# A change to a kernel

A Trainium2 kernel in Tile for eight cores. Each change is traced through the code before it is run; then its result is given, and at the end why.

## The inputs

From the reference program:

~~~python
kernel_name = 'mk_xattn_ffn_d1_seqx_r4_ec5ece'
~~~

The reference program's inputs, by name, type and shape, before any split over the cores:

~~~text
x: bfloat16 [8, 512, 256]
ctx_1024: bfloat16 [8, 1601, 256]
L0_xattn_Wq: bfloat16 [256, 256]
L0_xattn_bq: bfloat16 [256]
L0_xattn_Wk: bfloat16 [256, 256]
L0_xattn_bk: bfloat16 [256]
L0_xattn_Wv: bfloat16 [256, 256]
L0_xattn_bv: bfloat16 [256]
L0_xattn_Wo: bfloat16 [256, 256]
L0_xattn_bo: bfloat16 [256]
L0_ffn_w_gate: bfloat16 [704, 256]
L0_ffn_w_up: bfloat16 [704, 256]
L0_ffn_w_down: bfloat16 [256, 704]
~~~

## The kernel

This version passes the check below.

~~~python
from contextlib import ExitStack
import concourse.bass as bass
from concourse import mybir
from concourse.masks import make_identity
F32 = mybir.dt.float32
BF = mybir.dt.bfloat16
I32 = mybir.dt.int32
ALU = mybir.AluOpType
ACTF = mybir.ActivationFunctionType
AX = mybir.AxisListType
ALL = ("core_a", "core_b", "hbm")
B, S, D, SK, H, HD, FI = 8, 512, 256, 1601, 16, 16, 704
NT = 13
HORD = (0, 2, 4, 6, 1, 3, 5, 7)
GROUPS = [list(range(8))]
BIG = float(2**22)
SAFE = 60.0
SHRINK = 1.0 + 2.0**-20
def input_shard_spec():
    return {
        "x": (ALL, None, None),
        "ctx_1024": (ALL, None, None),
        "L0_ffn_w_gate": (ALL, None),
        "L0_ffn_w_up": (ALL, None),
        "L0_ffn_w_down": (ALL, None),
    }
def kernel(tc, ins, outs):
    nc = tc.nc
    with tc.sbuf_pool(name="const", bufs=1) as cp, tc.sbuf_pool(
        name="work", bufs=3
    ) as wp, tc.sbuf_pool(name="single", bufs=1) as lp, tc.sbuf_pool(name="pt", bufs=5) as ptp, tc.psum_pool(
        name="psA", bufs=1
    ) as psA:
        _kernel(tc, nc, ins, outs, cp, lp, wp, ptp, psA)
def _kernel(tc, nc, ins, outs, cp, lp, wp, ptp, psA):
    x_d, ctx_d, out_d = ins["x"], ins["ctx_1024"], outs[0]
    ET = mybir.EngineType
    every = {ET.PE, ET.Activation, ET.DVE, ET.Pool}
    es = ExitStack()
    es.enter_context(tc.manual_schedule(engines=every))
    V, A, G, T = nc.vector, nc.scalar, nc.gpsimd, nc.tensor
    xs = cp.tile([128, 4, D], BF, name="xs")
    xsrc = x_d[0].rearrange("(t p) d -> p t d", p=128)
    wnat = {k: cp.tile([128, 2, D], BF, name="n" + k) for k in ("Wq", "Wk", "Wv", "Wo")}
    cx = cp.tile([128, 12, D], BF, name="cx")
    cxl = cp.tile([65, D], BF, name="cxl")
    csrc = ctx_d[0, 0:1536].rearrange("(p t) d -> p t d", t=12)
    bcol = cp.tile([128, 4, 2], BF, name="bcol")
    bo_b = cp.tile([128, D], BF, name="bo_b")
    wsh = cp.tile([88, 54, 16], BF, name="wsh")
    wshf = wsh[:].rearrange("p n c -> p (n c)")
    def wload(eng, k):
        eng.dma_start(out=wnat[k][:], in_=ins["L0_xattn_" + k][:, :].rearrange("(b p) d -> p b d", p=128))
    def bload(i, k):
        nc.sync.dma_start(
            out=bcol[:, i], in_=ins["L0_xattn_" + k][:].rearrange("(b p) -> p b", p=128), allow_slow_non_contiguous=True
        )
    nc.sync.dma_start(out=xs[:, 0:2], in_=xsrc[:, 0:2])
    wload(A, "Wk")
    nc.sync.dma_start(out=cx[:, 0:4], in_=csrc[:, 0:4])
    wload(nc.sync, "Wq")
    bload(0, "bq")
    bload(1, "bk")
    wload(nc.sync, "Wv")
    nc.sync.dma_start(out=cx[:, 4:8], in_=csrc[:, 4:8])
    nc.sync.dma_start(out=cx[:, 8:12], in_=csrc[:, 8:12])
    nc.sync.dma_start(out=cxl[:], in_=ctx_d[0, 1536:1601])
    nc.sync.dma_start(out=xs[:, 2:4], in_=xsrc[:, 2:4])
    for i, k in enumerate(("w_gate", "w_up")):
        nc.sync.dma_start(out=wshf[:, i * 256 : i * 256 + 256], in_=ins["L0_ffn_" + k][:, :])
    for i in range(2):
        nc.sync.dma_start(out=wshf[32 * i : 32 * i + 32, 512:864], in_=ins["L0_ffn_w_down"][:, 352 * i : 352 * i + 352])
    wload(nc.sync, "Wo")
    bload(2, "bv")
    nc.sync.dma_start(out=bo_b[:], in_=ins["L0_xattn_bo"][:].unsqueeze(0).to_broadcast([128, D]))
    warm = cp.tile([128, 1], F32, name="warm")
    mhalf = cp.tile([128, 4], F32, name="mhalf")
    G.memset(mhalf[:], -0.5)
    pows = cp.tile([128, 2], F32, name="pows")
    G.memset(wsh[64:88, 32:54], 0.0)
    G.memset(pows[:, 0:1], -0.5)
    G.memset(pows[:, 1:2], 0.5)
    A.activation(out=warm[:], in_=mhalf[:, 0:1], func=ACTF.Exp)
    ident = cp.tile([128, 128], BF, name="ident")
    make_identity(nc, ident[:])
    pi = cp.tile([128, 1], I32, name="pi")
    G.iota(pi[:], pattern=[[0, 1]], base=0, channel_multiplier=1)
    vaug = cp.tile([128, NT, H, HD + 1], BF, name="vaug")
    hi = lp.tile([128, 8], I32, name="hi")
    G.iota(hi[:], pattern=[[1, 8]], base=0, channel_multiplier=0)
    bones = cp.tile([128, 8], BF, name="bones")
    hp = lp.tile([128, 1], I32, name="hp")
    hpf = lp.tile([128, 1], F32, name="hpf")
    hif = lp.tile([128, 8], F32, name="hif")
    V.tensor_scalar(out=hp[:], in0=pi[:], scalar1=4, scalar2=None, op0=ALU.logical_shift_right)
    V.tensor_scalar(out=pi[:], in0=pi[:], scalar1=16, scalar2=4, op0=ALU.bitwise_and, op1=ALU.logical_shift_right)
    msk = cp.tile([128, 2], F32, name="msk")
    V.tensor_copy(out=msk[:, 1:2], in_=pi[:])
    V.tensor_scalar(out=msk[:, 0:1], in0=msk[:, 1:2], scalar1=-1.0, scalar2=1.0, op0=ALU.mult, op1=ALU.add)
    bcf = cp.tile([128, 2, 2], F32, name="bcf")
    bqm = cp.tile([128, 2, 2], F32, name="bqm")
    def rstd(mv, n):
        ve = wp.tile([128, 2], F32, name="ve", tag="ve")
        r = wp.tile([128, 2], F32, name="rs", tag="rs")
        G.tensor_scalar(out=ve[:, :n], in0=mv[:, :n, 1], scalar1=1e-5, scalar2=1.0, op0=ALU.add, op1=ALU.mult)
        G.tensor_tensor(out=r[:, :n], in0=ve[:, :n], in1=mhalf[:, :n], op=ALU.pow)
        return r
    xn = cp.tile([128, 4, D], BF, name="xn")
    def ln1(t0):
        st = wp.tile([128, 2, 6], F32, name="st", tag="st")
        mv = wp.tile([128, 2, 2], F32, name="mv", tag="mv")
        for t in range(2):
            V.bn_stats(out=st[:, t], in_=xs[:, t0 + t])
        for t in range(2):
            V.bn_aggr(out=mv[:, t], in_=st[:, t])
        r1 = rstd(mv, 2)
        yield
        for t in range(2):
            V.tensor_scalar(
                out=xn[:, t0 + t], in0=xs[:, t0 + t], scalar1=mv[:, t, 0:1], scalar2=r1[:, t : t + 1], op0=ALU.subtract, op1=ALU.mult
            )
    def act_copy(out, in_):
        A.activation(out=out, in_=in_, func=ACTF.Copy)
    def dve_copy(out, in_):
        V.tensor_copy(out=out, in_=in_)
    wT = {k: cp.tile([128, 2, D], BF, name="T" + k) for k in wnat}
    xnT = cp.tile([128, 2, S], BF, name="xnT")
    qz = cp.tile([128, 2, 2, S], BF, name="qz")
    cT = cp.tile([128, 2, SK], BF, name="cT")
    kT = cp.tile([128, 2, SK], BF, name="kT")
    mstack = ExitStack()
    mpool = None
    def m_tile(shape, dt, name):
        return mpool.tile(shape, dt, name=name, tag="m")
    def wtrans(k, pt, copy):
        ps = pt([128, 2, 256], BF, "wtp")
        for ki in range(2):
            for ob in range(2):
                T.transpose(out=ps[:, ki, ob * 128 : ob * 128 + 128], in_=wnat[k][:, ob, ki * 128 : ki * 128 + 128], identity=ident[:])
        copy(wT[k][:], ps[:])
    def xtrans(t0, pt, copy):
        ps = pt([128, 2, 256], BF, "xtp")
        for ki in range(2):
            for t in range(2):
                T.transpose(out=ps[:, ki, t * 128 : t * 128 + 128], in_=xn[:, t0 + t, ki * 128 : ki * 128 + 128], identity=ident[:])
        copy(xnT[:, :, t0 * 128 : t0 * 128 + 256], ps[:])
    def qproj(b, q0, pt, split):
        ps = pt([128, 256], F32, "qps")
        for ki in range(2):
            T.matmul(ps[:], lhsT=wT["Wq"][:, ki, b * 128 : b * 128 + 128], rhs=xnT[:, ki, q0 : q0 + 256], start=ki == 0, stop=ki == 1)
        V.tensor_scalar(out=qz[:, b, 0, q0 : q0 + 256], in0=ps[:], scalar1=bcf[:, 0, b : b + 1], scalar2=msk[:, 0:1], op0=ALU.add, op1=ALU.mult)
        if split:
            A.activation(out=qz[:, b, 1, q0 : q0 + 256], in_=ps[:], func=ACTF.Identity, scale=msk[:, 1:2], bias=bqm[:, b, 1:2])
        else:
            V.tensor_scalar(out=qz[:, b, 1, q0 : q0 + 256], in0=ps[:], scalar1=bcf[:, 0, b : b + 1], scalar2=msk[:, 1:2], op0=ALU.add, op1=ALU.mult)
    def ctrans(t0, pt, copies):
        nj, m = (2, 128) if t0 < 12 else (1, 65)
        n = (nj - 1) * 128 + m
        ps = pt([128, 2, 256], BF, "ctp")
        for ki in range(2):
            for j in range(nj):
                src = cx[:, t0 + j] if t0 < 12 else cxl[:]
                T.transpose(out=ps[:, ki, j * 128 : j * 128 + m], in_=src[:, ki * 128 : ki * 128 + 128], identity=ident[:m, :m])
        o = t0 * 128
        if len(copies) == 1:
            copies[0](cT[:, :, o : o + n], ps[:, :, :n])
        else:
            for ki in range(2):
                copies[ki](cT[:, ki, o : o + n], ps[:, ki, :n])
    def kproj(t0, b, pt, act):
        n = 256 if t0 < 12 else 65
        o = t0 * 128
        ps = pt([128, 256], F32, "kps")
        for ki in range(2):
            T.matmul(ps[:, :n], lhsT=wT["Wk"][:, ki, b * 128 : b * 128 + 128], rhs=cT[:, ki, o : o + n], start=ki == 0, stop=ki == 1)
        if act:
            A.activation(out=kT[:, b, o : o + n], in_=ps[:, :n], func=ACTF.Identity, bias=bcf[:, 1, b : b + 1])
        else:
            V.tensor_scalar(out=kT[:, b, o : o + n], in0=ps[:, :n], scalar1=bcf[:, 1, b : b + 1], scalar2=None, op0=ALU.add)
    def vproj(t0, b, pt, copy):
        nj, m = (2, 128) if t0 < 12 else (1, 65)
        ps = pt([128, 2, 8, HD], F32, "vps")
        for j in range(nj):
            kk = (t0 + j) * 128
            for ki in range(2):
                T.matmul(
                    ps[:m, j], lhsT=cT[:, ki, kk : kk + m], rhs=wT["Wv"][:, ki, b * 128 : b * 128 + 128], start=ki == 0 and j == 0, stop=ki == 1, skip_group_check=True
                )
        copy(vaug[:m, t0 : t0 + nj, b * 8 : b * 8 + 8, :HD], ps[:m, :nj])
    with tc.psum_pool(name="psP", bufs=3) as psP, tc.psum_pool(name="psR", bufs=3) as psR:
        def p_tile(shape, dt, name):
            return psP.tile(shape, dt, name=name, tag="p")
        def r_tile(shape, dt, name):
            return psR.tile(shape, dt, name=name, tag="r")
        def a_tile(shape, dt, name):
            return psA.tile(shape, dt, name=name, tag="acc")
        ln = ln1(0)
        next(ln)
        G.memset(vaug[:, :, :, HD : HD + 1], 1.0)
        wtr = cp.tile([128, 544], BF, name="wtr")
        G.memset(wtr[96:128, 480:544], 0.0)
        ones = cp.tile([16, 128], BF, name="ones")
        G.memset(ones[:], 1.0)
        wtrans("Wk", p_tile, act_copy)
        ctrans(0, p_tile, (act_copy,))
        wtrans("Wq", p_tile, act_copy)
        for _ in ln:
            pass
        V.tensor_copy(out=bcf[:], in_=bcol[:, 0:2])
        ctrans(2, r_tile, (dve_copy,))
        xtrans(0, r_tile, dve_copy)
        V.tensor_tensor(out=bqm[:], in0=bcf[:, 0].unsqueeze(2).to_broadcast([128, 2, 2]), in1=msk[:].unsqueeze(1).to_broadcast([128, 2, 2]), op=ALU.mult)
        kproj(0, 0, r_tile, True)
        qproj(0, 0, a_tile, False)
        kproj(2, 0, r_tile, True)
        wtrans("Wv", r_tile, dve_copy)
        V.tensor_copy(out=hpf[:], in_=hp[:])
        V.tensor_copy(out=hif[:], in_=hi[:])
        V.tensor_scalar(out=bones[:], in0=hif[:], scalar1=hpf[:, 0:1], scalar2=None, op0=ALU.is_equal)
    ksq = cp.tile([128, 2, SK], BF, name="ksq")
    qsq = cp.tile([128, 2, 2, S], BF, name="qsq")
    flag = cp.tile([128, 1], I32, name="flag")
    o_true = cp.tile([128, 4, D], BF, name="o_true")
    nmx = cp.tile([128, 2, 16], BF, name="nmx")
    def square_k(b, t0, n):
        sl = slice(t0 * 128, min(SK, t0 * 128 + n))
        G.tensor_tensor(out=ksq[:, b, sl], in0=kT[:, b, sl], in1=kT[:, b, sl], op=ALU.mult)
    def square_q(b, q0):
        sl = slice(q0, q0 + 256)
        for par in range(2):
            G.tensor_tensor(out=qsq[:, b, par, sl], in0=qz[:, b, par, sl], in1=qz[:, b, par, sl], op=ALU.mult)
    def guard_norms():
        ps = m_tile([128, 17, 16], F32, "nps")
        first = True
        for t in range(17):
            m = 65 if t == 12 else 128
            for b in range(2):
                o = ps[:m, t, b * 8 : b * 8 + 8]
                if t < 13:
                    T.matmul(o, lhsT=ksq[:, b, t * 128 : t * 128 + m], rhs=bones[:], start=first, stop=True, skip_group_check=True)
                else:
                    q0 = (t - 13) * 128
                    for par in range(2):
                        T.matmul(o, lhsT=qsq[:, b, par, q0 : q0 + 128], rhs=bones[:], start=False, stop=par == 1, skip_group_check=True)
                first = False
        V.tensor_reduce(out=nmx[:, 0], in_=ps[:, 0:12].rearrange("p t h -> p h t"), axis=AX.X, op=ALU.max)
        V.tensor_tensor(out=nmx[:65, 0], in0=nmx[:65, 0], in1=ps[:65, 12], op=ALU.max)
        V.tensor_reduce(out=nmx[:, 1], in_=ps[:, 13:17].rearrange("p t h -> p h t"), axis=AX.X, op=ALU.max)
    hmx = cp.tile([16, 2], F32, name="hmx")
    unsafe = cp.tile([16, 1], BF, name="unsafe")
    def guard_heads():
        ps = m_tile([16, 2, 128], BF, "hps")
        for j in range(2):
            T.transpose(out=ps[:, j], in_=nmx[:, j], identity=ident[:])
        V.tensor_reduce(out=hmx[:], in_=ps[:], axis=AX.X, op=ALU.max)
        V.tensor_tensor(out=hmx[:, 0:1], in0=hmx[:, 0:1], in1=hmx[:, 1:2], op=ALU.mult)
        V.tensor_scalar(out=unsafe[:], in0=hmx[:, 0:1], scalar1=16.0 * SAFE * SAFE, scalar2=None, op0=ALU.is_gt)
    def guard_flag():
        ps = m_tile([128, 1], F32, "fps")
        T.matmul(ps[:], lhsT=ones[:], rhs=unsafe[:], start=True, stop=True)
        V.tensor_scalar(out=flag[:], in0=ps[:], scalar1=0.5, scalar2=None, op0=ALU.is_gt)
    def attention_true_max():
        kf = kT[:].rearrange("p b k -> p (b k)")
        qf = qz[:].rearrange("p b r s -> p (b r s)")
        of = o_true[:].rearrange("p q d -> p (q d)")
        with tc.For_i(0, 2) as b, tc.For_i(0, 8) as hh, tc.For_i(0, 4) as qt:
            qs = lp.tile([128, 128], BF, name="qs", tag="qs")
            hc = lp.tile([128, 1], F32, name="hc", tag="hc")
            V.tensor_copy(out=hc[:], in_=bones[:, bass.ds(hh, 1)])
            V.tensor_tensor(out=qs[:], in0=qf[:, bass.ds(b * (2 * S) + qt * 128, 128)], in1=qf[:, bass.ds(b * (2 * S) + S + qt * 128, 128)], op=ALU.add)
            V.tensor_scalar(out=qs[:], in0=qs[:], scalar1=hc[:, 0:1], scalar2=None, op0=ALU.mult)
            s1 = psS.tile([128, 1536], F32, name="s1", tag="S")
            s2 = psS.tile([128, 65], F32, name="s2", tag="S")
            for c in range(3):
                T.matmul(s1[:, c * 512 : c * 512 + 512], lhsT=qs[:], rhs=kf[:, bass.ds(b * SK + c * 512, 512)], start=True, stop=True)
            T.matmul(s2[:], lhsT=qs[:], rhs=kf[:, bass.ds(b * SK + 1536, 65)], start=True, stop=True)
            mx = lp.tile([128, 2], F32, name="mx", tag="mx")
            nm = lp.tile([128, 1], F32, name="nm", tag="nm")
            V.tensor_reduce(out=mx[:, 0:1], in_=s1[:], axis=AX.X, op=ALU.max)
            V.tensor_reduce(out=mx[:, 1:2], in_=s2[:], axis=AX.X, op=ALU.max)
            V.tensor_reduce(out=nm[:], in_=mx[:], axis=AX.X, op=ALU.max)
            V.tensor_scalar(out=nm[:], in0=nm[:], scalar1=-0.25, scalar2=None, op0=ALU.mult)
            p = lp.tile([128, SK], BF, name="ptrue", tag="ptrue")
            A.activation(out=p[:, 0:1536], in_=s1[:], func=ACTF.Exp, scale=0.25, bias=nm[:, 0:1])
            A.activation(out=p[:, 1536:1601], in_=s2[:], func=ACTF.Exp, scale=0.25, bias=nm[:, 0:1])
            tp = psS.tile([128, 13, 128], BF, name="tp", tag="S")
            for t in range(13):
                m = 128 if t < 12 else 65
                T.transpose(out=tp[:m, t], in_=p[:, t * 128 : t * 128 + m], identity=ident[:])
            pT = lp.tile([128, 13, 128], BF, name="pTtrue", tag="pTtrue")
            V.tensor_copy(out=pT[:, 0:12], in_=tp[:, 0:12])
            V.tensor_copy(out=pT[:65, 12], in_=tp[:65, 12])
            o = m_tile([128, HD + 1], F32, "otrue")
            for t in range(13):
                m = 128 if t < 12 else 65
                va = vaug[:m, t].rearrange("p h d -> p (h d)")
                T.matmul(o[:], lhsT=pT[:m, t], rhs=va[:, bass.ds(b * (8 * (HD + 1)) + hh * (HD + 1), HD + 1)], start=t == 0, stop=t == 12)
            rc = lp.tile([128, 1], F32, name="rc", tag="rc")
            V.reciprocal(out=rc[:], in_=o[:, HD : HD + 1])
            V.tensor_scalar(
                out=of[:, bass.ds(qt * D + hh * HD + b * 128, HD)],
                in0=o[:, :HD], scalar1=rc[:, 0:1], scalar2=None, op0=ALU.mult,
            )
    def guard():
        r = nc.values_load(flag[0:1, 0:1], engines=[ET.PE, ET.Activation, ET.DVE, ET.Pool, ET.SP], min_val=0, max_val=1)
        with tc.If(r > 0, preferred_fallthrough_block=False):
            attention_true_max()
    def select(ci, nq, q0):
        V.copy_predicated(Os[ci][:], flag[:].unsqueeze(2).to_broadcast([128, nq, D]), o_true[:, q0 // 128 : q0 // 128 + nq])
    def quant_steps(src, dst, nb, floor, tag, wp=wp, P=128):
        am = wp.tile([P, nb], F32, name="am", tag="am" + tag)
        sc = wp.tile([P, nb], F32, name="sc", tag="sc" + tag)
        rs = wp.tile([P, nb], F32, name="rq", tag="rq" + tag)
        t = wp.tile([P, nb, 16], F32, name="qt", tag="qt" + tag)
        M = wp.tile([P, nb, 16], F32, name="qM", tag="qM" + tag)
        V.tensor_reduce(out=am[:], in_=src, axis=AX.X, op=ALU.max, apply_absolute_value=True)
        V.tensor_scalar(out=sc[:], in0=am[:], scalar1=1.0 / 6.0, scalar2=floor, op0=ALU.mult, op1=ALU.max)
        V.tensor_scalar(out=rs[:], in0=sc[:], scalar1=SHRINK, scalar2=None, op0=ALU.mult)
        yield
        V.reciprocal(out=rs[:], in_=rs[:])
        V.tensor_tensor(out=t[:], in0=src, in1=rs[:].unsqueeze(2).to_broadcast([P, nb, 16]), op=ALU.mult)
        yield
        V.tensor_scalar(out=M[:].bitcast(I32), in0=t[:].bitcast(I32), scalar1=0x7FFFFFFF, scalar2=None, op0=ALU.bitwise_and)
        V.tensor_scalar(out=M[:], in0=M[:], scalar1=1.0, scalar2=BIG, op0=ALU.max, op1=ALU.mult)
        G.tensor_tensor(out=t[:], in0=t[:], in1=M[:], op=ALU.add)
        G.tensor_tensor(out=t[:], in0=t[:], in1=M[:], op=ALU.subtract)
        G.tensor_tensor(out=dst, in0=t[:], in1=sc[:].unsqueeze(2).to_broadcast([P, nb, 16]), op=ALU.mult)
    def quant(*args):
        for _ in quant_steps(*args):
            pass
    wq_s = cp.tile([88, 54, 16], BF, name="wq_s")
    wall = cp.tile([128, 8, 544], BF, name="wall")
    KD = (128, 128, 96)
    def weights_gather():
        wqf = wq_s[:].rearrange("p n c -> p (n c)")
        ps = m_tile([128, 544], BF, "wsp")
        for j in range(4):
            T.transpose(out=ps[:, j * 88 : j * 88 + 88], in_=wqf[:88, j * 128 : j * 128 + 128], identity=ident[:88, :88])
        for j, w in enumerate(KD):
            T.transpose(out=ps[:w, 352 + j * 64 : 416 + j * 64], in_=wqf[:64, 512 + j * 128 : 512 + j * 128 + w], identity=ident[:64, :64])
        V.tensor_copy(out=wtr[:, 0:480], in_=ps[:, 0:480])
        V.tensor_copy(out=wtr[:96, 480:544], in_=ps[:96, 480:544])
        with tc.collective(replica_groups=GROUPS, shared_outs=[wall[:]], sems=1) as cc:
            inc = cc.remote_dma_broadcast_einops(wall[:], wtr[:], remote_sem=cc.sems[0], repeat="R p f -> S p R f")
            cc.wait_inc(cc.sems[0], inc, acquire=[wall[:]])
    def gate_up(ps, xT, c):
        for k in range(2):
            for ki in range(2):
                o = (2 * k + ki) * 88
                T.matmul(
                    ps[:, k, :176].rearrange("p (r j) -> p r j", j=88), lhsT=xT[:, ki], rhs=wall[:, 2 * c : 2 * c + 2, o : o + 88],
                    start=ki == 0 and k == 0, stop=ki == 1, skip_group_check=True,
                )
    def down_proj(ps, hT, hf):
        for j, m in enumerate(KD):
            o = 352 + j * 64 + hf * 32
            T.matmul(
                ps.rearrange("p (r j) -> p r j", j=32), lhsT=hT[:m, j], rhs=wall[:m, :, o : o + 32],
                start=hf == 0 and j == 0, stop=hf == 1 and j == 2, skip_group_check=True,
            )
    crow = cp.tile([128, D], F32, name="crow_sb")
    xr = cp.tile([128, 4, D], F32, name="xr")
    xr_done = []
    def const_row():
        ps = m_tile([128, D], F32, "crow")
        for ki in range(2):
            T.matmul(ps[:], lhsT=bcol[:, 2, ki : ki + 1].to_broadcast([128, 128]), rhs=wT["Wo"][:, ki], start=ki == 0, stop=ki == 1)
        V.tensor_tensor(out=crow[:], in0=ps[:], in1=bo_b[:], op=ALU.add)
        for t in range(4):
            G.tensor_tensor(out=xr[:, t], in0=xs[:, t], in1=crow[:], op=ALU.add)
        xr_done.append(True)
    def rest():
        mt, dc = m_tile, dve_copy
        wqs = quant_steps(wsh[:], wq_s[:], 54, 1e-12, "w", lp, 88)
        ln = ln1(2)
        stages = [
            lambda: vproj(0, 0, mt, dc),
            lambda: vproj(2, 0, mt, dc),
            lambda: ctrans(4, mt, (dc,)),
            lambda: ctrans(6, mt, (dc,)),
            lambda: kproj(4, 0, mt, False),
            lambda: (kproj(6, 0, mt, False), next(wqs)),
            lambda: (vproj(4, 0, mt, dc), next(wqs)),
            lambda: (vproj(6, 0, mt, dc), next(wqs, None)),
            lambda: ctrans(8, mt, (dc,)),
            lambda: ctrans(10, mt, (dc,)),
            lambda: kproj(8, 0, mt, False),
            lambda: kproj(10, 0, mt, False),
            lambda: vproj(8, 0, mt, dc),
            lambda: vproj(10, 0, mt, dc),
            lambda: (ctrans(12, mt, (dc,)), next(ln)),
            lambda: kproj(12, 0, mt, False),
            lambda: (vproj(12, 0, mt, dc), next(ln, None)),
            lambda: qproj(1, 0, mt, False),
            lambda: kproj(0, 1, mt, False),
            lambda: kproj(2, 1, mt, False),
            lambda: vproj(0, 1, mt, dc),
            lambda: weights_gather(),
            lambda: vproj(2, 1, mt, dc),
            lambda: kproj(4, 1, mt, False),
            lambda: kproj(6, 1, mt, False),
            lambda: vproj(4, 1, mt, dc),
            lambda: vproj(6, 1, mt, dc),
            lambda: kproj(8, 1, mt, False),
            lambda: kproj(10, 1, mt, False),
            lambda: xtrans(2, mt, dc),
            lambda: vproj(8, 1, mt, dc),
            lambda: (qproj(0, 256, mt, False), square_q(0, 256)),
            lambda: vproj(10, 1, mt, dc),
            lambda: (qproj(1, 256, mt, False), square_q(1, 256)),
            lambda: (kproj(12, 1, mt, False), vproj(12, 1, mt, dc), square_k(1, 12, 65)),
            lambda: guard_norms(),
            lambda: wtrans("Wo", mt, dc),
            lambda: guard_heads(),
            lambda: guard_flag(),
            lambda: const_row(),
        ]
        pieces = [lambda t=t: square_k(0, t, 256) for t in range(0, 13, 2)] + [lambda: square_q(0, 0), lambda: square_q(1, 0)]
        pieces += [lambda t=t: square_k(1, t, 256) for t in range(0, 11, 2)]
        for j, f in enumerate(stages):
            f()
            if j == 14:
                G.memset(o_true[:], 0.0)
            if 16 <= j < 16 + len(pieces):
                pieces[j - 16]()
            yield 0
    def gather(qt, y):
        ev = cp.tile([128, 8, D], BF, name="every%d" % qt)
        with tc.collective(replica_groups=GROUPS, shared_outs=[ev[:]], sems=1) as cc:
            inc = cc.remote_dma_broadcast_einops(ev[:], y[:], remote_sem=cc.sems[0], repeat="R p f -> S p R f")
            cc.wait_inc(cc.sems[0], inc, acquire=[ev[:]])
        nc.sync.dma_start(out=out_d[:, qt * 128 : qt * 128 + 128, :].rearrange("r p d -> p r d"), in_=ev[:])
    ending = []
    def ffn(qt, O, lag=6):
        def transp(src, o, n):
            ps = m_tile([128, n, 128], BF, "ftp")
            w = src.shape[1] - 128 * (n - 1)
            for i in range(n):
                m = 128 if i < n - 1 else w
                T.transpose(out=ps[:m, i], in_=src[:, i * 128 : i * 128 + m], identity=ident[:])
            copy = act_copy if ending else dve_copy
            with tc.high_priority():
                if w == 128:
                    copy(o, ps[:])
                else:
                    copy(o[:, : n - 1], ps[:, : n - 1])
                    copy(o[:w, n - 1], ps[:w, n - 1])
        oT = wp.tile([128, 2, 128], BF, name="oT", tag="oT")
        transp(O, oT[:], 2)
        yield 0
        while not xr_done:
            yield -1
        ps = m_tile([128, D], F32, "aps")
        for ki in range(2):
            T.matmul(ps[:], lhsT=oT[:, ki], rhs=wT["Wo"][:, ki], start=ki == 0, stop=ki == 1)
        x2 = wp.tile([128, D], F32, name="x2", tag="x2")
        with tc.high_priority():
            V.tensor_tensor(out=x2[:], in0=ps[:], in1=xr[:, qt], op=ALU.add)
        st = wp.tile([128, 6], F32, name="st2", tag="st2")
        mv = wp.tile([128, 1, 2], F32, name="mv2", tag="mv2")
        V.bn_stats(out=st[:], in_=x2[:])
        V.bn_aggr(out=mv[:, 0], in_=st[:])
        with tc.high_priority():
            r = rstd(mv, 1)
        xm = wp.tile([128, 16, 16], F32, name="xm", tag="xm")
        V.tensor_scalar(out=xm[:].rearrange("p a b -> p (a b)"), in0=x2[:], scalar1=mv[:, 0, 0:1], scalar2=r[:, 0:1], op0=ALU.subtract, op1=ALU.mult)
        xq = wp.tile([128, D], BF, name="xq", tag="xq")
        quant(xm[:], xq[:].rearrange("p (a b) -> p a b", b=16), 16, 1e-12, "x")
        yield 5
        xT = wp.tile([128, 2, 128], BF, name="xT", tag="xT")
        transp(xq, xT[:], 2)
        yield 0
        hq = wp.tile([128, FI], BF, name="hq", tag="hq")
        cw = FI // 4
        for hf in range(2):
            g_s = wp.tile([128, 2 * cw], F32, name="g_s", tag="g_s")
            a_s = wp.tile([128, 2 * cw], F32, name="a_s", tag="a_s")
            for j in range(2):
                c = j * cw
                ps = m_tile([128, 2, 256], F32, "gu")
                gate_up(ps, xT, 2 * hf + j)
                with tc.high_priority():
                    V.tensor_copy(out=g_s[:, c : c + cw], in_=ps[:, 0, :cw])
                    V.tensor_tensor(out=a_s[:, c : c + cw], in0=g_s[:, c : c + cw], in1=ps[:, 1, :cw], op=ALU.mult)
                yield 0
            h2 = wp.tile([128, 22, 16], F32, name="h2", tag="h2")
            A.activation(out=g_s[:], in_=g_s[:], func=ACTF.Tanh, scale=0.5)
            V.scalar_tensor_tensor(out=h2[:].rearrange("p a b -> p (a b)"), in0=g_s[:], scalar=1.0, in1=a_s[:], op0=ALU.add, op1=ALU.mult)
            quant(h2[:], hq[:, hf * 352 : hf * 352 + 352].rearrange("p (a b) -> p a b", b=16), 22, 2e-12, "h")
        yield -lag
        hT = wp.tile([128, 2, 3, 128], BF, name="hT", tag="hT")
        for hf in range(2):
            transp(hq[:, hf * 352 : hf * 352 + 352], hT[:, hf], 3)
            yield 0
        ps = m_tile([128, D], F32, "dps")
        for hf in range(2):
            down_proj(ps[:], hT[:, hf], hf)
        y = wp.tile([128, D], BF, name="y", tag="y")
        if ending:
            yh = wp.tile([128, D], F32, name="yh", tag="yh")
            A.activation(out=yh[:], in_=ps[:], func=ACTF.Copy, scale=0.5)
            G.tensor_tensor(out=y[:], in0=yh[:], in1=x2[:], op=ALU.add)
            return gather(qt, y)
        with tc.high_priority():
            V.scalar_tensor_tensor(out=y[:], in0=ps[:], scalar=0.5, in1=x2[:], op0=ALU.mult, op1=ALU.add)
        gather(qt, y)
    def make_groups():
        out = []
        for ci, (q0, n) in enumerate(((0, 256), (256, 128), (384, 128))):
            per = 512 // n
            for b in range(2):
                banks = []
                for c in range(3):
                    for hs in (HORD[:4], HORD[4:]):
                        for t0 in range(4 * c, 4 * c + 4, per):
                            for h in hs:
                                banks.append([(h, t0 + j, j * n) for j in range(per)])
                gs = [(banks[i : i + 3], 128, 512) for i in range(0, len(banks), 3)]
                tl = [[(2 * k, 12, 0), (2 * k + 1, 12, n)] for k in range(4)]
                gs += [(tl[0:2], 65, 2 * n), (tl[2:4], 65, 2 * n)]
                for i, g in enumerate(gs):
                    out.append((ci, q0, n, b, i == 0, i == len(gs) - 1) + g)
        return out
    pools = ExitStack()
    psS = pools.enter_context(tc.psum_pool(name="psS", bufs=2, reuse_waits="tile"))
    mpool = mstack.enter_context(tc.psum_pool(name="psM", bufs=1))
    groups = make_groups()
    pts = {}
    Os = {}
    acc = None
    def emit_qk(i):
        ci, q0, n, b, first, last, banks, rows, w = groups[i]
        sp = psS.tile([128, 3, 512], F32, name="S", tag="S")
        pt = ptp.tile([128, 3, 512], BF, name="P", tag="P")
        for bi, bank in enumerate(banks):
            for h, t, col in bank:
                r = 32 * (h // 2)
                T.matmul(
                    sp[:rows, bi, col : col + n],
                    lhsT=kT[r : r + 32, b, t * 128 : t * 128 + rows],
                    rhs=qz[r : r + 32, b, h % 2, q0 : q0 + n],
                    start=True,
                    stop=True,
                    tile_position=(r, 0),
                    skip_group_check=True,
                )
        nb = len(banks)
        A.activation(out=pt[:rows, :nb, :w], in_=sp[:rows, :nb, :w], func=ACTF.Exp, scale=0.25)
        pts[i] = pt
    def emit_av(i):
        nonlocal acc
        ci, q0, n, b, first, last, banks, rows, w = groups[i]
        nq = n // 128
        pt = pts.pop(i)
        if first:
            acc = psA.tile([128, nq, 8, HD + 1], F32, name="acc", tag="acc")
        st = first
        for bi, bank in enumerate(banks):
            for h, t, col in bank:
                for q in range(nq):
                    T.matmul(
                        acc[:, q, h],
                        lhsT=pt[:rows, bi, col + q * 128 : col + q * 128 + 128],
                        rhs=vaug[:rows, t, b * 8 + h],
                        start=st,
                        stop=t == 12,
                        skip_group_check=True,
                    )
                    st = False
        if last:
            if b == 0:
                Os[ci] = wp.tile([128, nq, D], BF, name="O", tag="O%d" % ci)
            with tc.high_priority():
                rec = wp.tile([128, nq, 8], F32, name="rec", tag="rec%d" % nq)
                V.reciprocal(out=rec[:], in_=acc[:, :, :, HD])
                V.tensor_tensor(
                    out=Os[ci][:, :, b * 128 : b * 128 + 128].rearrange("p q (h d) -> p q h d", d=HD),
                    in0=acc[:, :, :, :HD],
                    in1=rec[:].unsqueeze(3).to_broadcast([128, nq, 8, HD]),
                    op=ALU.mult,
                )
            if b == 1 and ci > 0:
                select(ci, nq, q0)
            return b == 1
        return False
    def ffn_tail(qt, O):
        def bank(tag, shape=(128, 2, 256)):
            return psT.tile(list(shape), F32, name="t" + tag, tag=tag)
        A.activation(out=warm[:], in_=O[:, 128:129], func=ACTF.Silu)
        def transp(src, dst, tag, w):
            ps = bank(tag, (128, 2, 128))
            for i in range(2):
                wi = min(128, w - 128 * i)
                T.matmul(ps[:wi, i], lhsT=src[:, i * 128 : i * 128 + wi], rhs=ident[:], start=i == 0, stop=True, skip_group_check=True)
            return ps
        oT = lp.tile([128, 2, 128], BF, name="oTl")
        ps = transp(O, oT, "a", 256)
        V.tensor_copy(out=oT[:], in_=ps[:])
        ps = bank("b", (128, D))
        for ki in range(2):
            T.matmul(ps[:], lhsT=oT[:, ki], rhs=wT["Wo"][:, ki], start=ki == 0, stop=ki == 1)
        x2 = lp.tile([128, D], F32, name="x2l")
        V.tensor_tensor(out=x2[:], in0=ps[:], in1=xr[:, qt], op=ALU.add)
        st = lp.tile([128, 6], F32, name="stl")
        mv = lp.tile([128, 2], F32, name="mvl")
        V.bn_stats(out=st[:], in_=x2[:])
        V.bn_aggr(out=mv[:], in_=st[:])
        xc = lp.tile([128, 16, 16], F32, name="xc")
        V.tensor_scalar(out=xc[:].rearrange("p a b -> p (a b)"), in0=x2[:], scalar1=mv[:, 0:1], scalar2=-1.0, op0=ALU.subtract, op1=ALU.mult)
        ve = lp.tile([128, 1], F32, name="vel")
        r = lp.tile([128, 2], F32, name="rl")
        G.tensor_scalar(out=ve[:], in0=mv[:, 1:2], scalar1=1e-5, scalar2=SHRINK * SHRINK, op0=ALU.add, op1=ALU.mult)
        G.tensor_tensor(out=r[:], in0=ve[:].to_broadcast([128, 2]), in1=pows[:], op=ALU.pow)
        def quant2(src, dst, nb, tag, late, r):
            am = lp.tile([128, nb], F32, name="am" + tag)
            sc = lp.tile([128, nb], F32, name="sc" + tag)
            rs = lp.tile([128, nb], F32, name="rq" + tag)
            t = lp.tile([128, nb, 16], F32, name="qt" + tag)
            M = lp.tile([128, nb, 16], F32, name="qM" + tag)
            full = [128, nb, 16]
            V.tensor_reduce(out=am[:], in_=src, axis=AX.X, op=ALU.max, apply_absolute_value=True)
            if r is None:
                V.tensor_scalar(out=sc[:], in0=am[:], scalar1=-1.0 / 6.0, scalar2=-1e-12, op0=ALU.mult, op1=ALU.min)
            else:
                V.tensor_scalar(out=am[:], in0=am[:], scalar1=-SHRINK / 6.0, scalar2=None, op0=ALU.mult)
                V.tensor_scalar(out=sc[:], in0=am[:], scalar1=r, scalar2=-1e-12, op0=ALU.mult, op1=ALU.min)
            V.reciprocal(out=rs[:], in_=sc[:])
            V.scalar_tensor_tensor(out=t[:], in0=src, scalar=-1.0 / SHRINK if r is None else r, in1=rs[:].unsqueeze(2).to_broadcast(full), op0=ALU.mult, op1=ALU.mult)
            yield
            A.activation(out=M[:], in_=t[:], func=ACTF.Abs, scale=BIG)
            yield
            V.scalar_tensor_tensor(out=t[:], in0=M[:], scalar=BIG, in1=t[:], op0=ALU.max, op1=ALU.add)
            V.scalar_tensor_tensor(out=t[:], in0=M[:], scalar=BIG, in1=t[:], op0=ALU.max, op1=ALU.subtract)
            (V if late else G).tensor_tensor(out=dst, in0=t[:], in1=sc[:].unsqueeze(2).to_broadcast(full), op=ALU.mult)
        yield
        xq = lp.tile([128, D], BF, name="xql")
        for _ in quant2(xc[:], xq[:].rearrange("p (a b) -> p a b", b=16), 16, "xl", True, r[:, 0:1]):
            pass
        yield
        xT = lp.tile([128, 2, 128], BF, name="xTl")
        ps = transp(xq, xT, "a", 256)
        V.tensor_copy(out=xT[:], in_=ps[:])
        gs, hqs = [], []
        for hf in range(2):
            h = lp.tile([128, 22, 16], F32, name="hl%d" % hf)
            hff = h[:].rearrange("p a b -> p (a b)")
            for j in range(2):
                gu = bank(("g0", "g1", "g2", "b")[2 * hf + j])
                gate_up(gu, xT, 2 * hf + j)
                s = lp.tile([128, 176], F32, name="sl%d%d" % (hf, j))
                A.activation(out=s[:], in_=gu[:, 0, :176], func=ACTF.Silu)
                V.tensor_tensor(out=hff[:, 176 * j : 176 * j + 176], in0=s[:], in1=gu[:, 1, :176], op=ALU.mult)
            hq = lp.tile([128, 352], BF, name="hql%d" % hf)
            gs.append(quant2(h[:], hq[:].rearrange("p (a b) -> p a b", b=16), 22, "hl%d" % hf, hf == 1, None))
            hqs.append(hq)
            next(gs[hf])
        yield
        dps = bank("d", (128, D))
        hTs = [lp.tile([128, 3, 128], BF, name="hTl%d" % c) for c in range(2)]
        def turn(c):
            ps = bank(("g0", "a")[c], (128, 3, 128))
            for j, m in enumerate(KD):
                T.matmul(ps[:m, j], lhsT=hqs[c][:, j * 128 : j * 128 + m], rhs=ident[:], start=j == 0, stop=True, skip_group_check=True)
            act_copy(hTs[c][:, 0:2], ps[:, 0:2])
            V.tensor_copy(out=hTs[c][:96, 2], in_=ps[:96, 2])
        next(gs[0])
        next(gs[1])
        for g in gs:
            for _ in g:
                pass
        for c in range(2):
            turn(c)
        for c in range(2):
            down_proj(dps[:], hTs[c], c)
        y = lp.tile([128, D], BF, name="yl")
        V.tensor_tensor(out=y[:], in0=dps[:], in1=x2[:], op=ALU.add)
        gather(qt, y)
    side = []
    def add_side(prio, gen, at):
        side.append([prio, at, gen])
        side.sort(key=lambda e: e[0])
    def run_side(i):
        for e in side:
            if e[1] <= i:
                try:
                    n = next(e[2])
                    e[1] = i + 1 + max(n, -n - 1)
                    if n >= 0:
                        return True
                except StopIteration:
                    side.remove(e)
                    return run_side(i)
        return False
    add_side(1, rest(), -3)
    emit_qk(0)
    emit_qk(1)
    for i in range(-3, 0):
        run_side(i)
    queue = [0, 1]
    for i in range(2, len(groups) + 2):
        if i == 39:
            guard()
            select(0, 2, 0)
            es.close()
            es.enter_context(tc.manual_schedule(engines={ET.PE, ET.Activation}))
        if i < len(groups):
            emit_qk(i)
            queue.append(i)
        short = i < len(groups) and groups[i][8] < 512
        busy = i < len(groups) - 1 and not (short and groups[i][5])
        if busy:
            run_side(i)
        k = 1 if len(queue) <= 3 else 2
        if queue and groups[queue[0]][4] and queue[0] > 0 and len(queue) == 3 and i < len(groups):
            k = 0
        for _ in range(k):
            if queue:
                j = queue.pop(0)
                if emit_av(j):
                    ci = groups[j][0]
                    if ci == 0:
                        add_side(0.5, ffn(0, Os[0][:, 0]), i + 1)
                        add_side(3, ffn(1, Os[0][:, 1]), i + 1)
                    elif ci == 1:
                        add_side(0, ffn(2, Os[1][:, 0], 4), i + 1)
    while queue:
        emit_av(queue.pop(0))
    es.close()
    mstack.close()
    pools.close()
    with ExitStack() as es:
        mpool = es.enter_context(tc.psum_pool(name="psM2", bufs=1, reuse_waits="tile"))
        psT = es.enter_context(tc.psum_pool(name="psT", bufs=1, reuse_waits="tile"))
        es.enter_context(tc.manual_schedule(engines={ET.PE, ET.Activation}))
        tail = ffn_tail(3, Os[2][:, 0])
        next(tail)
        ending.append(True)
        while side:
            i += 1
            run_side(i)
        for _ in tail:
            pass
~~~

## The check

Each version is built for the chip and then run in the instruction-level simulator with its race detector on. The run must end, and the outputs must be finite and agree with the reference within bounds. A version can fail by a data race, a semaphore race, a deadlock, NaN or inf, wrong values, a read of memory that it has not written, or a refusal by the build. The simulator fills memory that was never written with NaN and refuses most reads of bytes that still belong to an earlier tile. Tile gives a tile its slot at its first write; tiles of one tag take their slots in the order in which the code first writes them, while other ready work may be reordered; a deadlock over slots is found when the kernel is built.

## Change 1, to the kernel above

~~~diff
--- before.py
+++ after.py
@@ -128,6 +128,10 @@
     qz = cp.tile([128, 2, 2, S], BF, name="qz")
     cT = cp.tile([128, 2, SK], BF, name="cT")
     kT = cp.tile([128, 2, SK], BF, name="kT")
+    qw = [[cp.tile([128, 8, 256], BF, name="qw%d%d" % (b, c)) for c in range(2)] for b in range(2)]
+    def widen(b, q0):
+        for p in range(4):
+            nc.sync.dma_start(out=qw[b][q0 // 256][32 * p : 32 * p + 32, 2 * p : 2 * p + 2], in_=qz[32 * p : 32 * p + 32, b, :, q0 : q0 + 256])
     mstack = ExitStack()
     mpool = None
     def m_tile(shape, dt, name):
@@ -196,6 +200,7 @@
             return psA.tile(shape, dt, name=name, tag="acc")
         ln = ln1(0)
         next(ln)
+        G.memset(qw[0][0][:], 0.0)
         G.memset(vaug[:, :, :, HD : HD + 1], 1.0)
         wtr = cp.tile([128, 544], BF, name="wtr")
         G.memset(wtr[96:128, 480:544], 0.0)
@@ -212,6 +217,9 @@
         V.tensor_tensor(out=bqm[:], in0=bcf[:, 0].unsqueeze(2).to_broadcast([128, 2, 2]), in1=msk[:].unsqueeze(1).to_broadcast([128, 2, 2]), op=ALU.mult)
         kproj(0, 0, r_tile, True)
         qproj(0, 0, a_tile, False)
+        widen(0, 0)
+        for b, c in ((1, 0), (0, 1), (1, 1)):
+            G.memset(qw[b][c][:], 0.0)
         kproj(2, 0, r_tile, True)
         wtrans("Wv", r_tile, dve_copy)
         V.tensor_copy(out=hpf[:], in_=hp[:])
@@ -387,11 +395,10 @@
             lambda: kproj(8, 0, mt, False),
             lambda: kproj(10, 0, mt, False),
             lambda: vproj(8, 0, mt, dc),
+            lambda: (qproj(1, 0, mt, False), widen(1, 0)),
             lambda: vproj(10, 0, mt, dc),
-            lambda: (ctrans(12, mt, (dc,)), next(ln)),
-            lambda: kproj(12, 0, mt, False),
+            lambda: (ctrans(12, mt, (dc,)), kproj(12, 0, mt, False), next(ln)),
             lambda: (vproj(12, 0, mt, dc), next(ln, None)),
-            lambda: qproj(1, 0, mt, False),
             lambda: kproj(0, 1, mt, False),
             lambda: kproj(2, 1, mt, False),
             lambda: vproj(0, 1, mt, dc),
@@ -405,9 +412,9 @@
             lambda: kproj(10, 1, mt, False),
             lambda: xtrans(2, mt, dc),
             lambda: vproj(8, 1, mt, dc),
-            lambda: (qproj(0, 256, mt, False), square_q(0, 256)),
+            lambda: (qproj(0, 256, mt, False), widen(0, 256), square_q(0, 256)),
             lambda: vproj(10, 1, mt, dc),
-            lambda: (qproj(1, 256, mt, False), square_q(1, 256)),
+            lambda: (qproj(1, 256, mt, False), widen(1, 256), square_q(1, 256)),
             lambda: (kproj(12, 1, mt, False), vproj(12, 1, mt, dc), square_k(1, 12, 65)),
             lambda: guard_norms(),
             lambda: wtrans("Wo", mt, dc),
@@ -534,11 +541,12 @@
         pt = ptp.tile([128, 3, 512], BF, name="P", tag="P")
         for bi, bank in enumerate(banks):
             for h, t, col in bank:
-                r = 32 * (h // 2)
+                r, m = (32 * (h // 2), 32) if i < 3 else (0, 128)
+                qs = qz[r : r + 32, b, h % 2, q0 : q0 + n] if i < 3 else qw[b][q0 // 256][:, h, q0 % 256 : q0 % 256 + n]
                 T.matmul(
                     sp[:rows, bi, col : col + n],
-                    lhsT=kT[r : r + 32, b, t * 128 : t * 128 + rows],
-                    rhs=qz[r : r + 32, b, h % 2, q0 : q0 + n],
+                    lhsT=kT[r : r + m, b, t * 128 : t * 128 + rows],
+                    rhs=qs,
                     start=True,
                     stop=True,
                     tile_position=(r, 0),
~~~

### Trace

1. Hunks in order.
 - Four const tiles `qw[b][c]`, [128, 8, 256] BF, and `widen`, four SP DMAs from `qz` to `qw`.
 - A Pool memset of `qw[0][0]` before the `vaug` memset.
 - `widen(0, 0)` after the first `qproj`, then three Pool memsets.
 - Stage list: `qproj(1, 0)` with its widen moves up, `ctrans(12)` and `kproj(12, 0)` merge, and the old `qproj(1, 0)` stage goes.
 - `widen(0, 256)` and `widen(1, 256)` join the late `qproj` stages.
 - `emit_qk`: groups 0 to 2 keep 32-row operands. Later groups use all 128 rows of `kT` and `qw`, at `tile_position=(0, 0)`.

2. Does the wide product equal the narrow one? `widen` writes partitions 32p to 32p+31, heads 2p and 2p+1, from `qz[..., b, :, q0:q0+256]`: [32, 2, 256] on both sides. Head h=5 has p=2 and parity 1, which matches `h % 2` with r=64. All other rows of head 5 hold the memset's zero, and `qz` already masks the other 16 rows by parity. `kproj` writes all 128 rows of `kT`, so the added terms are zero times finite numbers. The sums agree.

3. Are the matmul operands legal? `lhsT` is [128, 128] or [128, 65] from partition 0; `rhs` is [128, 256] or [128, 128], 512 columns at most. `q0 % 256` gives 0, 0 and 128 for the three ci values, and `q0 // 256` gives 0, 1, 1. Two matmuls with `start=True` share a bank at ci 0. The Trainium skill's PSUM page says that `first_mm` clears bits and keeps data, and each is a complete one-matmul group, so the first half survives.

4. Do row tiles collide in PSUM when narrow and wide groups meet? Tag "S" has two slots. Group 3 takes group 1's slot, which the Exp must release first. Group 2, narrow, sits in the other slot.

5. Is each `qw` written before its first read? A ci 0, b half has 48 banks, so 16 groups plus 2 tails: 18. Stage k runs at i=k-1 for k at least 3.
 - `qw[0][0]`: prologue; first read at i=3.
 - `qw[1][0]`: stage 13 at i=12; first read at group 18.
 - `qw[0][1]`: stage 30 at i=29; first read at group 36.
 - `qw[1][1]`: stage 32 at i=31; read in the later b=1 groups of ci 1.
 Each memset precedes its widen in the code, and Tile's tracked write-write and read-write dependencies order Pool, the DMA and PE. SP is used for DMA already, and its sources come from earlier `qproj` writes, so no cycle shows.

6. Did the shuffled stages leave a late producer? `vproj(10, 0)` moves to stage 14, i=13; t=10 first appears in group 12 (banks 36 to 38), whose `emit_av` runs at i=14. `kproj(12, 0)` is at i=14 and the tail group 16 is emitted at i=16. `vproj(12, 0)` is at i=15, ahead of `emit_av(16)`. `kproj(0, 1)` and `kproj(2, 1)` fall at i=16 and 17, before group 18. `vproj(0, 1)` is at i=18, before `emit_av(18)` at 20 or later.

7. Do the indexed pieces still follow their inputs? `square_k(0, 12)` comes at j=22, `square_q(1, 0)` at j=24, and `square_k(1, 10)` at j=30, after `kproj(10, 1)` at stage 27. `guard_flag` is stage 37, i=36, before `guard()` at i=39. `ln` is advanced at stages 15 and 16, and `xtrans(2)` at 28 follows. The merged stage takes the single "m" slot twice: the DVE copy of `ctrans` precedes the bias add of `kproj` on DVE, and PE waits only on that copy.

8. Space per partition, rounding each tile to 32 bytes. Each new tile is 8 * 256 * 2 = 4096 B; four are 16384 B. The four SBUF pools stay open throughout.
 - const before: from `xs` to `wsh` 15072; through `vaug` 22528; masks, `xn`, `wT`, `xnT`, `qz` to 34944; `cT` and `kT` at 6432 each to 47808; `wtr`, `ones`, `ksq`, `qsq` to 59680; through `wq_s` 63616; `wall` 72320; `crow` and `xr` 77440; four `every` tiles 93824.
 - work, one slot of each tag: small statistics, `oT`, `x2`, `xm`, `xq` 3296; the x quantiser 2240; `xT` 512; `hq`, `g_s`, `a_s`, `h2` 5632; the h quantiser 3104; `hT` 1536; `y` and `yh` 1536; O tags 2048; `rec` tags 96. That is 20000, times three: 60000.
 - single: small 128; true-max tiles 6944; weight quantiser 7584; the tail's first tiles 2688; its x quantiser 2240; `xql` and `xTl` 1024; `hl` 2816; `sl` 2816; `hql` 1408; two h quantisers 6208; `hTl` 1536. Total 35392.
 - pt: 5 * 3072 = 15360.
 Before: 204576 B. After: 220960 B.

9. Against which limit? The Trainium skill's SBUF page gives 224 KiB active and about 208 KiB usable once the 16 KiB descriptor scratch is reserved: 212992 B. The old total left 8416 B; the new one is 7968 B over. Could unused slots close the gap? Tags O0, O1 and O2 each hold one tile in three slots, which would free at most 4096 B; `yh` could free about 2048 B. That is 6144 B, still short. Without the scratch the limit is 229376 B and the kernel would fit; the printed code does not set that reserve.

10. Weighing. Arithmetic, order, row coverage and PSUM use close. The place that stays open is space: 220960 B against about 208 KiB, certain on every schedule if the reserve applies and met at build. The doubt is whether the full scratch is withheld. The forecast is a refusal by the build for lack of SBUF.

Verdict before the run: the build refuses it (chance of passing: 38 in 100).

### Result

The version was refused by the build.

~~~text
ValueError: Not enough space for pool "pt" with 15 kb per partition, max_allocated=0 in MemoryType.SB. There was 6.5625 kb per partition left
Pool allocated at kernel.py:38
~~~

## Trying a fix

Steps 8 and 9 found this fault: SBUF runs out. Pool "pt" needs 15 kb and 6.5625 kb is left, a gap of 8640 B, slightly above their 7968 B. Sharing one `qw` per `b` frees 8192 B; single-slot O tags free 4096 B.

~~~diff
--- before.py
+++ after.py
@@ -129,8 +129,8 @@
     cT = cp.tile([128, 2, SK], BF, name="cT")
     kT = cp.tile([128, 2, SK], BF, name="kT")
-    qw = [[cp.tile([128, 8, 256], BF, name="qw%d%d" % (b, c)) for c in range(2)] for b in range(2)]
+    qw = [cp.tile([128, 8, 256], BF, name="qw%d" % b) for b in range(2)]
     def widen(b, q0):
         for p in range(4):
-            nc.sync.dma_start(out=qw[b][q0 // 256][32 * p : 32 * p + 32, 2 * p : 2 * p + 2], in_=qz[32 * p : 32 * p + 32, b, :, q0 : q0 + 256])
+            nc.sync.dma_start(out=qw[b][32 * p : 32 * p + 32, 2 * p : 2 * p + 2], in_=qz[32 * p : 32 * p + 32, b, :, q0 : q0 + 256])
     mstack = ExitStack()
     mpool = None
@@ -201,5 +201,5 @@
         ln = ln1(0)
         next(ln)
-        G.memset(qw[0][0][:], 0.0)
+        G.memset(qw[0][:], 0.0)
         G.memset(vaug[:, :, :, HD : HD + 1], 1.0)
         wtr = cp.tile([128, 544], BF, name="wtr")
@@ -219,6 +219,5 @@
         qproj(0, 0, a_tile, False)
         widen(0, 0)
-        for b, c in ((1, 0), (0, 1), (1, 1)):
-            G.memset(qw[b][c][:], 0.0)
+        G.memset(qw[1][:], 0.0)
         kproj(2, 0, r_tile, True)
         wtrans("Wv", r_tile, dve_copy)
@@ -415,10 +414,10 @@
             lambda: (qproj(0, 256, mt, False), widen(0, 256), square_q(0, 256)),
             lambda: vproj(10, 1, mt, dc),
-            lambda: (qproj(1, 256, mt, False), widen(1, 256), square_q(1, 256)),
+            lambda: (qproj(1, 256, mt, False), square_q(1, 256)),
             lambda: (kproj(12, 1, mt, False), vproj(12, 1, mt, dc), square_k(1, 12, 65)),
             lambda: guard_norms(),
             lambda: wtrans("Wo", mt, dc),
             lambda: guard_heads(),
-            lambda: guard_flag(),
+            lambda: (guard_flag(), widen(1, 256)),
             lambda: const_row(),
         ]
@@ -543,5 +542,5 @@
             for h, t, col in bank:
                 r, m = (32 * (h // 2), 32) if i < 3 else (0, 128)
-                qs = qz[r : r + 32, b, h % 2, q0 : q0 + n] if i < 3 else qw[b][q0 // 256][:, h, q0 % 256 : q0 % 256 + n]
+                qs = qz[r : r + 32, b, h % 2, q0 : q0 + n] if i < 3 else qw[b][:, h, q0 % 256 : q0 % 256 + n]
                 T.matmul(
                     sp[:rows, bi, col : col + n],
@@ -578,5 +577,5 @@
         if last:
             if b == 0:
-                Os[ci] = wp.tile([128, nq, D], BF, name="O", tag="O%d" % ci)
+                Os[ci] = lp.tile([128, nq, D], BF, name="O", tag="O%d" % ci)
             with tc.high_priority():
                 rec = wp.tile([128, nq, 8], F32, name="rec", tag="rec%d" % nq)
~~~

The patch frees 12288 B against a gap of 8640 B, leaving 3648 B. `widen(0, 256)` at i=29 follows group 17, the last reader of the first half; `widen(1, 256)` now runs at i=36, after group 35 and before group 46. Zero blocks stay valid because the rewritten blocks are the same. Each O tag holds one tile. The remaining risk is a race or a numeric fault in the wide matmuls that the refusal hid. Chance of passing: 82 in 100.

The patched version passed the check.

The run confirms that the pools now fit and that the wide product passes; the patched version was not run on a chip. The patch cures the space fault. It gives up separate storage for the two query halves: each second-half `widen` waits for the last matmul that reads the first half, and `widen(1, 256)` moves later. No run tested the single-slot O tags alone. `yh`, three slots in `wp`, is another place to save.

## Why change 1 failed

Every pool open at the same time must fit in what is left per partition, whichever tiles are in use; this comes from the message and from the Trainium skill's SBUF page, about 208 KiB after the scratch. Before the change 7744 B of slack protected these lines: 16384 B added less 8640 B missing. The bytes of a tile can be written again only after the earlier reads of those bytes, which the order of groups and stages allows here.

On a chip. The build refuses this version, so no program exists and nothing reaches a chip.

The trace in hindsight. The forecast was right, and steps 8 and 9 decided it by the right cause. Step 8 is false at "Total 35392": it omits `yl` (512 B), so `single` is 35904 B. Its "Before: 204576 B. After: 220960 B" becomes 205088 B and 221472 B. Step 9's "left 8416 B" and "7968 B over" become 7904 B and 8480 B; the message gives 7744 B and 8640 B. Step 10 repeats the false 220960 B. The remaining 160 B are not explained by the printed lines. The open doubt whether the 16 KiB scratch is withheld is settled in substance: without it the kernel would have fitted. The doubt about unused slots also closes: the build did not reclaim them by itself. In the patched version the O tags get one slot each in `lp`, and by the count their 4096 B close the gap only together with the 8192 B from the shared `qw`.

To carry over. When new tiles go into any SBUF pool, add up, over all SBUF pools open at the same time, the largest tile of every tag times its bufs per partition, down to the last tail tile, and compare with about 208 KiB before weighing order or arithmetic.
